# A change to a kernel

A Trainium2 kernel in raw Bass. Each change is traced through the code before it is run; then its result is given, and at the end why.

## The inputs

From the reference program:

~~~python
kernel_name = 'mk_gps_d2_gnn_r8_18c931'
~~~

The reference program's inputs, by name, type and shape:

~~~text
x: float32 [6250, 256]
src: int32 [100000]
dst: int32 [100000]
edge_weight: float32 [100000]
L0_gnn_W_l: float32 [256, 256]
L0_gnn_b_l: float32 [256]
L0_gnn_W_r: float32 [256, 256]
L0_gnn_b_r: float32 [256]
L0_gnn_att: float32 [8, 32]
L0_gnn_bias: float32 [256]
L0_mix_Wq: float32 [256, 256]
L0_mix_bq: float32 [256]
L0_mix_Wk: float32 [256, 256]
L0_mix_bk: float32 [256]
L0_mix_Wv: float32 [256, 256]
L0_mix_bv: float32 [256]
L0_mix_Wfc: float32 [256, 256]
L0_mix_bfc: float32 [256]
L0_ffn_Wg: float32 [256, 8]
L0_ffn_bg: float32 [8]
L0_ffn_W1: float32 [8, 256, 512]
L0_ffn_b1: float32 [8, 512]
L0_ffn_W2: float32 [8, 512, 256]
L0_ffn_b2: float32 [8, 256]
L1_gnn_W1: float32 [256, 64]
L1_gnn_b1: float32 [64]
L1_gnn_W2: float32 [64, 256]
L1_gnn_b2: float32 [256]
L1_mix_w_qkv: float32 [256, 768]
L1_mix_b_qkv: float32 [768]
L1_mix_kln_g: float32 [32]
L1_mix_kln_b: float32 [32]
L1_mix_vln_g: float32 [32]
L1_mix_vln_b: float32 [32]
L1_mix_w1: float32 [256, 256]
L1_mix_b1: float32 [256]
L1_mix_w2: float32 [256, 256]
L1_mix_b2: float32 [256]
L1_ffn_gate_w: float32 [256, 8]
L1_ffn_gate_b: float32 [8]
L1_ffn_w1: float32 [8, 256, 1024]
L1_ffn_b1: float32 [8, 1024]
L1_ffn_w2: float32 [8, 1024, 256]
L1_ffn_b2: float32 [8, 256]
~~~

## The kernel

This version passes the check below. Parts that the changes do not touch are left out, as marked.

~~~python
from contextlib import ExitStack
import numpy as np
import concourse.bass as bass
from concourse import mybir
ALU = mybir.AluOpType
ACT = mybir.ActivationFunctionType
AX = mybir.AxisListType
F32 = mybir.dt.float32
BF16 = mybir.dt.bfloat16
I32 = mybir.dt.int32
U32 = mybir.dt.uint32
P = 128
N = 6250
D = 256
E = 100000
H = 8
HC = D // H
KC = D // P
NB = (N + P - 1) // P
LAST = N - (NB - 1) * P
# ... lines 21 to 23 left out
GS = 8
# ... lines 25 to 30 left out
AW = D + H + 2
# ... lines 32 to 35 left out
EPS = 1e-5
SLOPE = 0.2
MH = 64
# ... lines 39 to 45 left out
FMAX = 3.4028234e38
# ... lines 47 to 49 left out
        self.eng, self.sem, self.base, self.n, self.first = eng, sem, 0, 0, 0
    def did(self, ins):
        ins.then_inc(self.sem, 1)
        self.n += 1
    def sync(self):
        self.eng.wait_ge(self.sem, self.base + self.n)
    def begin(self, per):
        self.first, self.per, self.n = self.base + self.n, per, 0
    def at(self, k):
        self.base, self.n = self.first + k * self.per, 0
# ... lines 60 to 66 left out
        for lag, work, n in stages:
# ... lines 68 to 70 left out
    last = min(n for _, _, n in stages) // unroll
# ... lines 72 to 82 left out
def at_least(k, n):
    return not isinstance(k, int) or k >= n
class Chip:
    pass
def end_stage(nc, m):
    nc.clear_and_free_semaphores(m.live)
    m.live.clear()
    nc.all_engine_barrier()
def edge_steps(nc, m, a):
    with ExitStack() as ctx:
        def sb(name, shape, dt=F32):
            return ctx.enter_context(nc.sbuf_tensor("es_" + name, shape, dt))
        def ps(name):
            return ctx.enter_context(nc.psum_tensor("es_" + name, [P, 512], F32))
# ... lines 97 to 123 left out
        bank = [ps(f"bank{i}") for i in range(4)]
# ... lines 125 to 127 left out
        rowsin, stored, floats = m.sem("es_rowsin"), m.sem("es_stored"), m.sem("es_floats")
        turned, turnedback, chain = m.sem("es_turned"), m.sem("es_turnedback"), m.sem("es_chain")
# ... lines 130 to 294 left out
def project_nodes(nc, m, a):
    with ExitStack() as ctx:
        def sb(name, shape, dt=F32):
            return ctx.enter_context(nc.sbuf_tensor("pn_" + name, shape, dt))
# ... lines 299 to 301 left out
        st = m.st
# ... lines 303 to 310 left out
        xn = sb("xn", [P, 2, D])
        xt = sb("xt", [P, 2, D])
        xls = sb("xls", [P, 2, LW])
        kv = sb("kv", [P, 2, 2 * D])
        bank = [ctx.enter_context(nc.psum_tensor(f"pn_bank{i}", [P, 512], F32)) for i in range(8)]
# ... lines 316 to 320 left out
        xt_stored, xl_stored = [s["xtst0"], s["xtst1"]], [s["xlst0"], s["xlst1"]]
# ... lines 322 to 379 left out
                def normalise(k, u, r):
                    if at_least(k, 2):
                        dve.wait_ge(s["xt_made"], k - 1)
                    xk = x[:, k, :] if isinstance(k, int) else x[:, bass.ds(k, 1), :].rearrange("p a d -> p (a d)")
                    nc.vector.tensor_scalar(xn[:, u, :], xk, m.mean[:, bass.ds(k, 1)], m.rstd[:, bass.ds(k, 1)],
                                            ALU.subtract, ALU.mult).then_inc(s["xn_ready"], 1)
# ... lines 386 to 405 left out
                def evacuate(k, u, r):
                    act.wait_ge(s["xt_made"], k + 1)
                    if at_least(k, 2):
                        act.wait_ge(s["kv_made"], k - 1)
                        act.wait_ge(xt_stored[u], 16 * r)
                    nc.scalar.copy(xt[:, u, :], xt_ps[u][:, 0:D]).then_inc(s["xt_ready"], 1)
# ... lines 412 to 425 left out
                def turn(k, u, r):
                    pe.wait_ge(s["xn_ready"], k + 1)
                    if at_least(k, 2):
                        pe.wait_ge(s["xt_ready"], k - 1)
                    for q in range(KC):
                        last = nc.tensor.transpose(xt_ps[u][:, q * P:(q + 1) * P], xn[:, u, q * P:(q + 1) * P], m.ident[:, :])
                    last.then_inc(s["xt_made"], 1)
# ... lines 433 to 453 left out
def score_edges(nc, m, a):
    with ExitStack() as ctx:
        def sb(name, shape, dt=F32):
            return ctx.enter_context(nc.sbuf_tensor("se_" + name, shape, dt))
        def ps(name, shape, dt=F32):
            return ctx.enter_context(nc.psum_tensor("se_" + name, shape, dt))
        GP = GS // 2
        HS = GS // 2
        idx = sb("idx", [P, 4, HS], U32)
# ... lines 463 to 474 left out
        landed, stored = [s[f"xj{u}"] for u in range(4)], [s[f"st{u}"] for u in range(4)]
        key = m.big1[:, 0:CL]
        table = m.xl_d.rearrange("b p d -> (b p) d")
        with nc.Block() as block:
            @block.gpsimd
            def _(pool):
                def gather(h, u, r):
# ... lines 482 to 485 left out
                    nc.gpsimd.tensor_copy(idx[:, u, :], m.src[:, bass.ds(h * HS, HS)]).then_inc(s["indexed"], 1)
                    pool.wait_ge(s["indexed"], h + 1)
                    pool.sem_inc(s["issued"], 1)
# ... lines 489 to 493 left out
            def _(sp):
# ... lines 495 to 497 left out
                def store(h, u, r):
                    sp.wait_ge(landed[u], 16 * HS * (r + 1))
                    sp.dma_start(m.xj_d[bass.ds(h, 1)].rearrange("a p n -> (a p) n"),
                                 half_of(u).rearrange("p k d -> p (k d)")).then_inc(stored[u], 16)
# ... lines 502 to 556 left out
            def _(pe):
# ... lines 558 to 578 left out
                def turn(q, v, r):
# ... lines 580 to 600 left out
def normalise_edges(nc, m, a):
    with ExitStack() as ctx:
        def sb(name, shape, dt=F32):
            return ctx.enter_context(nc.sbuf_tensor("ne_" + name, shape, dt))
# ... lines 605 to 608 left out
        bank = [ctx.enter_context(nc.psum_tensor(f"ne_bank{i}", [P, 512], F32)) for i in range(4)]
# ... lines 610 to 644 left out
                    V.tensor_copy(al[:, q * 512:(q + 1) * 512], bank[q % 4][:, :]).then_inc(s["back"], 1)
# ... lines 646 to 696 left out
            def _(act):
                act.wait_ge(s["w"], 1)
                nc.scalar.activation(lnw[:, :], lnw[:, :], ACT.Ln).then_inc(s["ln"], 1)
                for q in range(4):
                    act.wait_ge(s["exps"], q + 1)
                    o = slice(q * CL // 4, (q + 1) * CL // 4)
                    nc.scalar.activation(al[:, o], al[:, o], ACT.Exp).then_inc(s["exped"], 1)
# ... lines 704 to 727 left out
def aggregate_edges(nc, m, a):
    with ExitStack() as ctx:
        def sb(name, shape, dt=F32):
            return ctx.enter_context(nc.sbuf_tensor("ae_" + name, shape, dt))
        v = sb("v", [P, 3, GS, AW])
        oh = sb("oh", [P, 2, GS, P])
        bank = [ctx.enter_context(nc.psum_tensor(f"ae_bank{i}", [P, 512], F32)) for i in range(8)]
        acc = m.big1[:, 0:NB * AW].rearrange("p (b d) -> p b d", d=AW)
        m.acc = acc
# ... lines 737 to 746 left out
        with nc.Block() as block:
# ... lines 748 to 758 left out
            def _(act):
                def weights(g, w, r):
                    act.wait_ge(landed[w % 3], 32 * (2 * r + w // 3 + 1))
                    nc.scalar.copy(v[:, w % 3, :, D:LW], exps(g, 0, GS)).then_inc(s["ex_ready"], 1)
                pipeline(act, NG, U, (0, weights))
            @block.gpsimd
            def _(pool):
                def scale_high(g, w, r):
                    pool.wait_ge(landed[w % 3], 32 * (2 * r + w // 3 + 1))
                    x, ex = scaled(w % 3, g, LOW, GS)
                    nc.gpsimd.tensor_tensor(x, x, ex, ALU.mult).then_inc(s["high_ready"], 1)
                pipeline(pool, NG, U, (0, scale_high))
# ... lines 771 to 812 left out
def block_rows(table, k):
    return table[bass.ds(k, 1)].rearrange("a p d -> (a p) d")
def of_block(t, k):
    return t[:, bass.ds(k, 1), :].rearrange("p a d -> p (a d)")
def expert_weights0(nc, m, ctx):
# ... lines 818 to 823 left out
    m.b2_0 = ctx.enter_context(nc.sbuf_tensor("b2_0", [P, NE, D], F32))
# ... lines 825 to 835 left out
def finish_attention(nc, m, a):
    with ExitStack() as ctx:
        def sb(name, shape, dt=F32):
            return ctx.enter_context(nc.sbuf_tensor("fa_" + name, shape, dt))
# ... lines 840 to 846 left out
        xs, xt = sb("xs", [P, 4, D]), sb("xt", [P, 4, D])
        xb, ga = sb("xb", [P, 2, D]), sb("ga", [P, 2, D])
        bank = [ctx.enter_context(nc.psum_tensor(f"fa_bank{i}", [P, 512], F32)) for i in range(6)]
# ... lines 850 to 852 left out
        with nc.Block() as block:
# ... lines 854 to 889 left out
            def _(dve):
# ... lines 891 to 915 left out
                def combine(k, u, r):
                    rd = of_block(rden, k).unsqueeze(2).to_broadcast([P, H, HC])
                    if at_least(k, 2):
                        dve.wait_ge(s["gb_ready"], k - 1)
                    V.tensor_tensor(ga[:, u % 2, :].rearrange("p (h c) -> p h c", h=H),
                                    m.acc[:, bass.ds(k, 1), 0:D].rearrange("p a (h c) -> p (a h) c", h=H), rd,
                                    ALU.mult).then_inc(s["ga_ready"], 1)
# ... lines 923 to 926 left out
                def finish(k, u, r):
                    dve.wait_ge(s["gb_ready"], k + 1)
                    dve.wait_ge(s["mixed"], k + 1)
                    V.tensor_tensor(m.acc[:, bass.ds(k, 1), 0:D].rearrange("p a d -> p (a d)"), ga[:, u % 2, :], bank[u % 2][:, 0:D],
                                    ALU.add).then_inc(s["res_ready"], 1)
# ... lines 932 to 936 left out
            def _(act):
                act.wait_ge(s["sqrt_in"], 1)
                nc.scalar.activation(m.tmp1[:, :], m.tmp0[:, :], ACT.Sqrt).then_inc(s["sqrt"], 1)
# ... lines 940 to 975 left out
def route(nc, m, a, layer):
    with ExitStack() as ctx:
        def sb(name, shape, dt=F32):
            return ctx.enter_context(nc.sbuf_tensor(f"r{layer}_" + name, shape, dt))
        wg, bg = sb("wg", [P, KC, NE]), sb("bg", [P, NE])
        xn, xt = sb("xn", [P, 4, D]), sb("xt", [P, 4, D])
# ... lines 982 to 991 left out
        bank = [ctx.enter_context(nc.psum_tensor(f"r{layer}_bank{i}", [P, 512], F32)) for i in range(8)]
# ... lines 993 to 996 left out
        res = m.acc
        pairs = 2 - layer
        def rows_of(k):
            return res[:, bass.ds(k, 1), 0:D].rearrange("p a d -> p (a d)")
        with nc.Block() as block:
            @block.sync
            def _(sp):
                w, b = (("L0_ffn_Wg", "L0_ffn_bg"), ("L1_ffn_gate_w", "L1_ffn_gate_b"))[layer]
                sp.dma_start(wg[:, :, :], a[w].rearrange("(c p) n -> p c n", p=P)).then_inc(s["weights"], 16)
                sp.dma_start(bg[:, :], a[b].partition_broadcast(P)).then_inc(s["weights"], 16)
# ... lines 1007 to 1025 left out
                        nc.gpsimd.tensor_copy(didx[:, u, e, :], m.slots[:, e, bass.ds(g * 7, 7)]).then_inc(s["indexed"], 1)
                    pool.wait_ge(s["d_ready"], 7 * g + 7)
                    pool.sem_inc(s["issued"], 1)
                    pool.wait_ge(s["indexed"], pairs * (g + 1))
                    pool.sem_inc(s["issued"], 1)
# ... lines 1031 to 1039 left out
            def _(dve):
# ... lines 1041 to 1044 left out
                def normalise(k, u, r):
                    if at_least(k, 4):
                        dve.wait_ge(s["xt_made"], k - 3)
                    V.tensor_scalar(xn[:, u, :], rows_of(k), m.mean[:, bass.ds(k, 1)], m.rstd[:, bass.ds(k, 1)],
                                    ALU.subtract, ALU.mult).then_inc(s["xn_ready"], 1)
# ... lines 1050 to 1150 left out
            def _(act):
# ... lines 1152 to 1158 left out
                def evacuate(k, u, r):
                    act.wait_ge(s["xt_made"], k + 1)
                    if at_least(k, 4):
                        act.wait_ge(s["g_made"], k - 3)
                    nc.scalar.copy(xt[:, u, :], bank[u][:, 0:D]).then_inc(s["xt_ready"], 1)
# ... lines 1164 to 1169 left out
            def _(pe):
                def turn(k, u, r):
                    pe.wait_ge(s["xn_ready"], k + 1)
                    if at_least(k, 4):
                        pe.wait_ge(s["xt_ready"], k - 3)
                    for q in range(KC):
                        last = nc.tensor.transpose(bank[u][:, q * P:(q + 1) * P], xn[:, u, q * P:(q + 1) * P], m.ident[:, :])
                    last.then_inc(s["xt_made"], 1)
# ... lines 1178 to 1192 left out
def experts0(nc, m, a):
    with ExitStack() as ctx:
        def sb(name, shape, dt=F32):
            return ctx.enter_context(nc.sbuf_tensor("e0_" + name, shape, dt))
        FC = F0 // P
        w1, b1, w2, b2 = m.w1_0, m.b1_0, m.w2_0, m.b2_0
        xs, xt = sb("xs", [P, 2, D]), sb("xt", [P, 2, D])
        hb, hg, ht = sb("hb", [P, F0]), sb("hg", [P, F0]), sb("ht", [P, 2, F0])
        y = sb("y", [P, 2, D])
        bank = [ctx.enter_context(nc.psum_tensor(f"e0_bank{i}", [P, 512], F32)) for i in range(8)]
# ... lines 1203 to 1206 left out
        with nc.Block() as block:
            @block.sync
            def _(sp):
# ... lines 1210 to 1213 left out
                def store(j, u, r):
                    sp.wait_ge(s["y_ready"], j + 1)
                    sp.dma_start(m.y0_d[bass.ds(j * P, P), :], y[:, u, :]).then_inc(y_out[u], 16)
# ... lines 1217 to 1220 left out
            def _(dve):
                V = nc.vector
                bias1_e = []
                def bias1(j, u, r):
# ... lines 1225 to 1230 left out
                    V.tensor_tensor(hb[:, :], h_ps[u][:, :], of_block(b1, e), ALU.add).then_inc(s["hb_ready"], 1)
# ... lines 1232 to 1237 left out
                def bias2(j, u, r):
# ... lines 1239 to 1244 left out
                    V.tensor_tensor(y[:, u, :], y_ps[u][:, 0:D], of_block(b2, e), ALU.add).then_inc(s["y_ready"], 1)
                pipeline(dve, T0, 2, (0, bias1), (1, turned), (2, bias2))
            @block.scalar
            def _(act):
                def evacuate(j, u, r):
                    act.wait_ge(s["xt_made"], j + 1)
                    if at_least(j, 2):
                        act.wait_ge(s["h_made"], j - 1)
                    nc.scalar.copy(xt[:, u, :], xt_ps[u][:, 0:D]).then_inc(s["xt_ready"], 1)
# ... lines 1254 to 1260 left out
            def _(pe):
                def turn(j, u, r):
                    pe.wait_ge(x_in[u], 16 * (r + 1))
                    if at_least(j, 2):
                        pe.wait_ge(s["xt_ready"], j - 1)
                    for c in range(KC):
                        last = nc.tensor.transpose(xt_ps[u][:, c * P:(c + 1) * P], xs[:, u, c * P:(c + 1) * P], m.ident[:, :])
                    last.then_inc(s["xt_made"], 1)
                up_e = []
                def up(j, u, r):
# ... lines 1271 to 1273 left out
                    pe.wait_ge(s["xt_ready"], j + 1)
                    if at_least(j, 2):
                        pe.wait_ge(s["hb_ready"], j - 1)
                    for c in range(KC):
                        last = nc.tensor.matmul(h_ps[u][:, :], xt[:, u, c * P:(c + 1) * P], w1[:, c, bass.ds(e * F0, F0)],
                                                start=(c == 0), stop=(c == KC - 1))
                    last.then_inc(s["h_made"], 1)
                def turn_h(j, u, r):
# ... lines 1282 to 1284 left out
                    for c in range(FC):
                        last = nc.tensor.transpose(ht_ps[u][:, c * P:(c + 1) * P], hg[:, c * P:(c + 1) * P], m.ident[:, :])
                    last.then_inc(s["ht_made"], 1)
                down_e = []
                def down(j, u, r):
                    if u == 0:
                        down_e[:] = experts_of(nc, m, mybir.EngineType.PE, j, 2)
                    e = down_e[u]
                    pe.wait_ge(s["ht_ready"], j + 1)
                    if at_least(j, 2):
                        pe.wait_ge(s["y_ready"], j - 1)
                    for c in range(FC):
                        last = nc.tensor.matmul(y_ps[u][:, 0:D], ht[:, u, c * P:(c + 1) * P], w2[c][:, bass.ds(e * D, D)],
# ... lines 1298 to 1369 stand in the diff
            return ctx.enter_context(nc.sbuf_tensor(f"v{which}_" + name, shape, dt))
        NR = NG // 2
        idx, rows = sb("idx", [P, 4, GS], U32), sb("rows", [P, 2, GS, MH])
        oh = sb("oh", [P, 2, GS, P])
        xt = sb("xt", [P, D])
        bank = [ctx.enter_context(nc.psum_tensor(f"v{which}_bank{i}", [P, 512], F32)) for i in range(8)]
        s = {n: m.sem(f"v{which}_" + n) for n in "indexed issued in0 in1 oh_ready summed added zeroed xt_in weights".split()}
        landed = [s["in0"], s["in1"]]
        table = m.t_d.rearrange("b p n -> (b p) n")
        if which == 0:
# ... lines 1380 to 1382 left out
            var, std, rstd = sb("var", [P, 2, H]), sb("std", [P, 2, H]), sb("rstd", [P, 2, H])
            kn, vn = sb("kn", [P, KC, P + 1]), sb("vn", [P, D])
            s.update({n: m.sem("v0_" + n) for n in ("chain centred kv_made kvb_ready squared summed16 var_ready std_ready rstd_ready "
                                                    "kn_ready kv_used").split()})
            mixed = s["kv_made"]
        else:
            w2, b2 = sb("w2", [P, KC, D]), sb("b2", [P, D])
            ht, xb = sb("ht", [P, KC, P]), sb("xb", [P, D])
            s.update({n: m.sem("v1_" + n) for n in "ht_made ht_ready out_made xn_ready xb_ready mixed res_ready".split()})
            mixed = s["ht_made"]
        with nc.Block() as block:
            @block.gpsimd
            def _(pool):
                def copy_indices(g, w, r):
                    if at_least(g, 4):
                        pool.wait_ge(landed[w % 2], 16 * GS * (2 * r + w // 2 - 1))
                    nc.gpsimd.tensor_copy(idx[:, w, :], m.src[:, bass.ds(g * GS, GS)]).then_inc(s["indexed"], 1)
                def gather(g, w, r):
# ... lines 1401 to 1403 left out
                    pool.wait_ge(s["indexed"], g + 1)
                    pool.sem_inc(s["issued"], 1)
                    for k in range(GS):
                        nc.gpsimd.indirect_dma_start(rows[:, u, k, :], None, table,
                                                     bass.IndirectOffsetOnAxis(ap=idx[:, w, k:k + 1], axis=0)).then_inc(landed[u], 16)
                pipeline(pool, NG, 4, (0, copy_indices), (1, gather))
            @block.sync
            def _(sp):
                if which == 0:
                    w = a["L1_mix_w_qkv"].rearrange("(c p) (h t d) -> c t p h d", p=P, h=H, t=3)
                    b = a["L1_mix_b_qkv"].rearrange("(h t d) -> t h d", h=H, t=3)
                    for t in range(2):
                        for c in range(KC):
                            sp.dma_start(wkv[:, c, t, :, :], w[c, 1 + t]).then_inc(s["weights"], 16)
                        sp.dma_start(bkv[:, t, :, :], b[1 + t].partition_broadcast(P)).then_inc(s["weights"], 16)
                else:
                    sp.dma_start(w2[:, :, :], a["L1_mix_w2"].rearrange("(c p) n -> p c n", p=P)).then_inc(s["weights"], 16)
                    sp.dma_start(b2[:, :], a["L1_mix_b2"].partition_broadcast(P)).then_inc(s["weights"], 16)
                def load(k, u, r):
                    if at_least(k, 1):
                        sp.wait_ge(mixed, k)
                    sp.dma_start(xt[:, :], block_rows(m.xnt_d, k)).then_inc(s["xt_in"], 16)
                pipeline(sp, NB, 1, (0, load))
            @block.vector
            def _(dve):
# ... lines 1429 to 1431 left out
                if which == 0:
                    c = Chain(dve, s["chain"])
                    dve.wait_ge(s["weights"], 16 * 2 * (KC + 1))
# ... lines 1435 to 1464 left out
                def scale(k, u, r):
# ... lines 1466 to 1484 left out
                def normalise(k, u, r):
# ... lines 1486 to 1491 left out
                def finish(k, u, r):
# ... lines 1493 to 1496 left out
                    res = of_block(m.acc, k)[:, 0:D]
# ... lines 1498 to 1529 left out
            def _(pe):
# ... lines 1531 to 1539 left out
                def project(k, u, r):
# ... lines 1541 to 1582 left out
def fold_mixer(nc, m, a, bank):
    with ExitStack() as ctx:
        def sb(name, shape, dt=F32):
            return ctx.enter_context(nc.sbuf_tensor("fm_" + name, shape, dt))
        b1row = sb("b1row", [P, MH])
        wqt, w1 = sb("wqt", [P, KC, D]), sb("w1", [P, KC, D])
# ... lines 1589 to 1596 left out
        with nc.Block() as block:
# ... lines 1598 to 1619 left out
            def _(dve):
                V, c = nc.vector, Chain(dve, s["chain"])
                dve.wait_ge(s["weights"], 16 * (5 + 2 * (P // HC) + 1 + H))
                dinv = m.dinv[:, :].unsqueeze(2).to_broadcast([P, NB, MH])
# ... lines 1624 to 1644 left out
                V.scalar_tensor_tensor(m.table[:, :, :], m.agg[:, :, :], 0.0, dinv, ALU.max, ALU.mult).then_inc(s["table"], 1)
# ... lines 1646 to 1669 left out
def finish_convolution(nc, m, a):
    with ExitStack() as ctx:
        def sb(name, shape, dt=F32):
            return ctx.enter_context(nc.sbuf_tensor("fc_" + name, shape, dt))
        w2, ut, us = sb("w2", [MH + 1, D]), sb("ut", [MH + 1, 4, P]), sb("us", [P, 4, MH])
        bank = [ctx.enter_context(nc.psum_tensor(f"fc_bank{i}", [P, 512], F32)) for i in range(6)]
        s = {n: m.sem("fc_" + n) for n in "weights chain ones u_ready ut_made ut_ready made res_ready stat".split()}
        with nc.Block() as block:
            @block.sync
            def _(sp):
                sp.dma_start(w2[0:MH, :], a["L1_gnn_W2"]).then_inc(s["weights"], 16)
                sp.dma_start(w2[MH:MH + 1, :], a["L1_gnn_b2"].rearrange("(a n) -> a n", a=1)).then_inc(s["weights"], 16)
            @block.vector
            def _(dve):
# ... lines 1684 to 1687 left out
                def scale(k, u, r):
                    if at_least(k, 4):
                        dve.wait_ge(s["ut_made"], k - 3)
                    V.tensor_scalar(us[:, u, :], of_block(m.agg, k), m.dinv[:, bass.ds(k, 1)], None, ALU.mult).then_inc(s["u_ready"], 1)
                def finish(k, u, r):
                    dve.wait_ge(s["made"], k + 1)
                    res = of_block(m.acc, k)[:, 0:D]
                    V.scalar_tensor_tensor(res, bank[4 + u % 2][:, 0:D], 0.0, res, ALU.max, ALU.add).then_inc(s["res_ready"], 1)
# ... lines 1696 to 1700 left out
            def _(act):
                def evacuate(k, u, r):
                    act.wait_ge(s["ut_made"], k + 1)
                    if at_least(k, 4):
                        act.wait_ge(s["made"], k - 3)
                    nc.scalar.copy(ut[0:MH, u, :], bank[u][0:MH, 0:P]).then_inc(s["ut_ready"], 1)
                pipeline(act, NB, 4, (0, evacuate))
            @block.tensor
            def _(pe):
                def turn(k, u, r):
                    if at_least(k, 4):
                        pe.wait_ge(s["ut_ready"], k - 3)
                    pe.wait_ge(s["u_ready"], k + 1)
                    nc.tensor.matmul(bank[u][0:MH, 0:P], us[:, u, :], m.ident[:, :], start=True, stop=True).then_inc(s["ut_made"], 1)
                def project(k, u, r):
                    pe.wait_ge(s["ut_ready"], k + 1)
                    if at_least(k, 2):
                        pe.wait_ge(s["res_ready"], k - 1)
                    nc.tensor.matmul(bank[4 + u % 2][:, 0:D], ut[:, u, :], w2[:, :], start=True, stop=True).then_inc(s["made"], 1)
# ... lines 1720 to 1726 left out
def load_expert_weights1(eng, m, a, u, e, loaded):
    w1, w2 = weights1(m)
    eng.dma_start(w1[:, u, :, :], a["L1_ffn_w1"][bass.ds(e, 1)].rearrange("a (c p) f -> p (a c) f", p=P)).then_inc(loaded, 16)
    eng.dma_start(w2[:, u, :, :], a["L1_ffn_w2"][bass.ds(e, 1)].rearrange("a (f p) d -> p (a f) d", p=P)).then_inc(loaded, 16)
def experts1(nc, m, a):
    with ExitStack() as ctx:
        def sb(name, shape, dt=F32):
            return ctx.enter_context(nc.sbuf_tensor("e1_" + name, shape, dt))
        FC, UT = F1 // P, CT // 2
        UR = UT * P
        NU = 2 * NE
        w1, w2 = weights1(m)
        b1, b2 = sb("b1", [P, NE, FC]), sb("b2", [P, NE, D])
        b1e = sb("b1e", [P, 2, FC])
        xs, xt = sb("xs", [P, UT, D]), sb("xt", [P, KC, UR])
        ht, y = sb("ht", [P, FC, UR]), sb("y", [P, UT, D])
        bank = [ctx.enter_context(nc.psum_tensor(f"e1_bank{i}", [P, 512], F32)) for i in range(8)]
# ... lines 1744 to 1746 left out
        with nc.Block() as block:
            @block.sync
            def _(sp):
# ... lines 1750 to 1761 left out
                def store(j, v, r):
                    sp.wait_ge(s["y_ready"], UT * (j + 1))
                    sp.dma_start(m.y1_d[bass.ds(j * UR, UR), :].rearrange("(t p) d -> p t d", p=P), y[:, :, :]).then_inc(s["y_out"], 16)
# ... lines 1765 to 1767 left out
            def _(dve):
                V = nc.vector
                def turned(j, v, r):
                    dve.wait_ge(s["xt_made"], j + 1)
                    if at_least(j, 1):
                        dve.wait_ge(s["h_made"], FC * j)
# ... lines 1774 to 1777 left out
                    for q in range(KC):
                        V.tensor_copy(xt[:, q, :], xt_ps[q][:, :]).then_inc(s["xt_ready"], 1)
                def finish(j, v, r):
# ... lines 1781 to 1783 left out
                    for t in range(UT):
                        dve.wait_ge(s["y_made"], UT * j + t + 1)
                        V.tensor_tensor(y[:, t, :], y_ps[(UT * v + t) % 2][:, 0:D], of_block(b2, e), ALU.add).then_inc(s["y_ready"], 1)
# ... lines 1787 to 1789 left out
            def _(act):
                def relu(j, v, r):
                    if at_least(j, 1):
                        act.wait_ge(s["down"], j)
                    act.wait_ge(s["xt_ready"], KC * (j + 1))
                    for f in range(FC):
                        act.wait_ge(s["h_made"], FC * j + f + 1)
# ... lines 1797 to 1800 left out
            def _(pe):
                def turn(j, v, r):
                    pe.wait_ge(s["x_in"], 16 * (j + 1))
                    if at_least(j, 1):
                        pe.wait_ge(s["xt_ready"], KC * j)
                    for q in range(KC):
                        for t in range(UT):
                            last = nc.tensor.transpose(xt_ps[q][:, t * P:(t + 1) * P], xs[:, t, q * P:(q + 1) * P], m.ident[:, :])
                    last.then_inc(s["xt_made"], 1)
                def up(j, v, r):
# ... lines 1811 to 1813 left out
                    pe.wait_ge(s["xt_ready"], KC * (j + 1))
                    for f in range(FC):
                        if f >= 2 or at_least(j, 1):
                            pe.wait_ge(s["h_ready"], FC * j + f - 1)
                        for q in range(KC):
                            last = nc.tensor.matmul(h_ps[f % 2][:, :], w1[:, u, q, f * P:(f + 1) * P], xt[:, q, :],
                                                    start=(q == 0), stop=(q == KC - 1))
                        last.then_inc(s["h_made"], 1)
                def down(j, v, r):
                    u = v // 2
                    pe.wait_ge(s["h_ready"], FC * (j + 1))
                    for t in range(UT):
                        if t >= 2 or at_least(j, 1):
                            pe.wait_ge(s["y_ready"], UT * j + t - 1)
                        for f in range(FC):
                            last = nc.tensor.matmul(y_ps[(UT * v + t) % 2][:, 0:D], ht[:, f, t * P:(t + 1) * P], w2[:, u, f, :],
                                                    start=(f == 0), stop=(f == FC - 1))
# ... lines 1831 to 1848 stand in the diff
                def gather(g, u, r):
# ... lines 1850 to 1857 stand in the diff
                    pool.sem_inc(s["issued"], 1)
                    for i in range(G):
                        for e in range(pairs):
                            nc.gpsimd.indirect_dma_start(y[:, u, e, i, :], None, table,
                                                         bass.IndirectOffsetOnAxis(ap=idx[:, u, e, i:i + 1], axis=0))\
                                .then_inc(y_in[u], 16)
                pipeline(pool, NGR, 2, (0, gather))
            @block.vector
# ... lines 1866 to 1918 stand in the diff
        return ctx.enter_context(nc.sbuf_tensor(name, shape, dt))
    def dram(name, shape, dt=F32):
        return nc.dram_tensor(name, shape, dt).ap()
    m.live = []
    def sem(name):
        m.live.append(nc.alloc_semaphore(name=name))
        return m.live[-1]
    m.sem = sem
    m.src_p, m.dst_p, m.w_p = dram("src_p", [EP], I32), dram("dst_p", [EP], I32), dram("w_p", [EP])
    m.btab_d, m.key_d = dram("btab_d", [SPAD], I32), dram("key_d", [SPAD, P])
    m.xnt_d, m.xl_d = dram("xnt_d", [NB, P, D]), dram("xl_d", [NB, P, LW])
    m.ident, m.iota, m.ones = sb("ident", [P, P]), sb("iota", [P, P]), sb("ones", [P, P])
    m.btab = sb("btab", [1, SPAD], I32)
    m.src, m.dl = sb("src_steps", [P, SPAD], U32), sb("dl_steps", [P, SPAD])
    m.w = sb("w_steps", [P, SPAD])
    m.buf0_d, m.y0_d = dram("buf0_d", [T0 * P, D]), dram("y0_d", [T0 * P, D])
    m.buf1_d, m.y1_d = dram("buf1_d", [NE * CT * P, D]), dram("y1_d", [NE * CT * P, D])
    m.dinv, m.prob, m.st, m.e8 = sb("dinv", [P, NB]), sb("prob", [P, NB]), sb("st", [P, NB, 6]), sb("e8", [P, NE])
    m.slots, m.back, m.etab = sb("slots", [P, 2, NB], U32), sb("back", [P, 2, NB], U32), sb("etab", [1, T0], I32)
    m.xj_d = dram("xj_d", [2 * NG, P, GS // 2 * LW])
    m.ex = sb("ex", [P, NS * H])
    m.mean, m.rstd = sb("mean", [P, NB]), sb("rstd", [P, NB])
    m.tmp0, m.tmp1 = sb("tmp0", [P, NB]), sb("tmp1", [P, NB])
    m.atta = sb("atta", [P, KC, H])
    m.kvt, m.bd = sb("kvt", [P, KC, P]), sb("bd", [P, KC, P])
    m.t_d = dram("t_d", [NB, P, MH])
    m.m2, m.c2 = sb("m2", [P, KC, D]), sb("c2", [P, KC])
    m.big0, m.big1 = sb("big0", [P, 2 * CL]), sb("big1", [P, 2 * CL + 8])
    m.table = m.big0[:, 0:NB * MH].rearrange("p (b n) -> p b n", n=MH)
    m.agg = m.big0[:, NB * MH:2 * NB * MH].rearrange("p (b n) -> p b n", n=MH)
    return m
def build(nc, a, out):
    with ExitStack() as ctx:
        m = memory(nc, ctx)
        m.out = out
        edge_steps(nc, m, a)
        end_stage(nc, m)
        for stage in (project_nodes, score_edges, normalise_edges, aggregate_edges, finish_attention):
            stage(nc, m, a)
            end_stage(nc, m)
        with ExitStack() as ffn:
            expert_weights0(nc, m, ffn)
            route(nc, m, a, 0)
# ... lines 1962 to 1970 stand in the diff
            end_stage(nc, m)
        finish_convolution(nc, m, a)
        end_stage(nc, m)
        route(nc, m, a, 1)
# ... lines 1975 to 1981 stand in the diff
    for name, turned in TURNED.items():
        arrays[turned] = np.ascontiguousarray(np.asarray(inputs[name]).T)
    qkv = np.asarray(inputs["L1_mix_w_qkv"]).reshape(D, H, 3 * HC)
    arrays["WqT1"] = np.ascontiguousarray(qkv[:, :, 0:HC].reshape(D, D).T)
    return arrays
def kernel(**inputs):
    import concourse.bacc as bacc
    from concourse.bass_utils import run_bass_kernel_spmd
    nc = bacc.Bacc("TRN2", target_bir_lowering=False, num_devices=1)
    arrays = laid_out(inputs)
    a = {n: nc.dram_tensor("in_" + n, v.shape, mybir.dt.from_np(v.dtype), kind="ExternalInput").ap() for n, v in arrays.items()}
    out = nc.dram_tensor("out", (N, D), F32, kind="ExternalOutput").ap()
# ... lines 1994 to 1996 left out
~~~

## The check

Each version is built for the chip and then run in the instruction-level simulator with its race detector on. The run must end, and the outputs must be finite and agree with the reference within bounds. A version can fail by a data race, a semaphore race, a deadlock, NaN or inf, wrong values, a read of memory that it has not written, or a refusal by the build. The simulator fills memory that was never written with NaN and refuses most reads of bytes that still belong to an earlier tile.

## Change 1, to the kernel above

~~~diff
--- before.py
+++ after.py
@@ -1298,72 +1298,141 @@
                                                 start=(c == 0), stop=(c == FC - 1))
                     last.then_inc(s["y_made"], 1)
                 pipeline(pe, T0, 2, (0, turn), (2, up), (4, down), (3, turn_h))
-def start_layer1(nc, m, a):
+def combine_and_project(nc, m, a):
     with ExitStack() as ctx:
         def sb(name, shape, dt=F32):
-            return ctx.enter_context(nc.sbuf_tensor("s1_" + name, shape, dt))
+            return ctx.enter_context(nc.sbuf_tensor("cp_" + name, shape, dt))
+        G = 7
+        NGR = NB // G
+        idx = sb("idx", [P, 2, 2, G], U32)
+        y = sb("y", [P, 2, 2, G, D])
         w1 = sb("w1", [P, KC, MH])
-        xn, xt = sb("xn", [P, 4, D]), sb("xt", [P, 4, D])
-        bank = [ctx.enter_context(nc.psum_tensor(f"s1_bank{i}", [P, 512], F32)) for i in range(6)]
-        s = {n: m.sem("s1_" + n) for n in "weights chain var std xn_ready xt_made xt_ready xts0 xts1 xts2 xts3 h_made t_ready stored".split()}
-        xt_stored = [s[f"xts{u}"] for u in range(4)]
+        xn, xt = sb("xn", [P, G, D]), sb("xt", [P, G, D])
+        bank = [ctx.enter_context(nc.psum_tensor(f"cp_bank{i}", [P, 512], F32)) for i in range(6)]
+        s = {n: m.sem("cp_" + n) for n in ("indexed issued y0 y1 used stat chain weights var std xn_ready xt_made xt_ready "
+                                           "xt_stored h_made t_ready stored").split()}
+        y_in = [s["y0"], s["y1"]]
+        def group(t, g):
+            return t[:, bass.ds(g * G, G)]
         with nc.Block() as block:
+            @block.gpsimd
+            def _(pool):
+                def gather(g, u, r):
+                    if at_least(g, 2):
+                        pool.wait_ge(y_in[u], 16 * G * 2 * r)
+                        pool.wait_ge(s["used"], g - 1)
+                    for e in range(2):
+                        nc.gpsimd.tensor_copy(idx[:, u, e, :], m.back[:, e, bass.ds(g * G, G)]).then_inc(s["indexed"], 1)
+                    pool.wait_ge(s["indexed"], 2 * (g + 1))
+                    pool.sem_inc(s["issued"], 1)
+                    for i in range(G):
+                        for e in range(2):
+                            nc.gpsimd.indirect_dma_start(y[:, u, e, i, :], None, m.y0_d,
+                                                         bass.IndirectOffsetOnAxis(ap=idx[:, u, e, i:i + 1], axis=0))\
+                                .then_inc(y_in[u], 16)
+                pipeline(pool, NGR, 2, (0, gather))
             @block.sync
             def _(sp):
                 sp.dma_start(w1[:, :, :], a["L1_gnn_W1"].rearrange("(c p) n -> p c n", p=P)).then_inc(s["weights"], 16)
-                def store(k, u, r):
-                    sp.wait_ge(s["xt_ready"], k + 1)
-                    sp.dma_start(block_rows(m.xnt_d, k), xt[:, u, :]).then_inc(xt_stored[u], 16)
-                pipeline(sp, NB, 4, (0, store))
-                sp.wait_ge(s["t_ready"], NB)
-                sp.dma_start(m.t_d.rearrange("b p n -> p b n"), m.table[:, :, :]).then_inc(s["stored"], 16)
-                sp.wait_ge(s["stored"], 16)
-                for u in range(4):
-                    sp.wait_ge(xt_stored[u], 16 * ((NB + 3 - u) // 4))
+                def store(g, u, r):
+                    sp.wait_ge(s["xt_ready"], G * (g + 1))
+                    sp.dma_start(m.xnt_d[bass.ds(g * G, G)].rearrange("b p d -> p b d"), xt[:, :, :]).then_inc(s["xt_stored"], 16)
+                    sp.wait_ge(s["t_ready"], G * (g + 1))
+                    sp.dma_start(m.t_d[bass.ds(g * G, G)].rearrange("b p n -> p b n"), m.table[:, bass.ds(g * G, G), :])\
+                        .then_inc(s["stored"], 16)
+                pipeline(sp, NGR, 2, (0, store))
+                sp.wait_ge(s["xt_stored"], 16 * NGR)
+                sp.wait_ge(s["stored"], 16 * NGR)
             @block.vector
             def _(dve):
+                V = nc.vector
                 c = Chain(dve, s["chain"])
-                finish_stats(dve, None, 0, nc, m, m.st, c, s["var"], s["std"])
-                def normalise(k, u, r):
-                    if at_least(k, 4):
-                        dve.wait_ge(s["xt_made"], k - 3)
-                    nc.vector.tensor_scalar(xn[:, u, :], of_block(m.acc, k)[:, 0:D], m.mean[:, bass.ds(k, 1)],
-                                            m.rstd[:, bass.ds(k, 1)], ALU.subtract, ALU.mult).then_inc(s["xn_ready"], 1)
-                def scale(k, u, r):
-                    dve.wait_ge(s["h_made"], k + 1)
-                    nc.vector.tensor_scalar(of_block(m.table, k), bank[4 + u % 2][:, 0:MH], m.dinv[:, bass.ds(k, 1)], None,
-                                            ALU.mult).then_inc(s["t_ready"], 1)
-                pipeline(dve, NB, 4, (0, normalise), (5, scale))
+                c.begin(10)
+                def combine(g, u, r):
+                    dve.wait_ge(y_in[u], 16 * G * 2 * (r + 1))
+                    c.at(g)
+                    y0, res = y[:, u, 0, :, :], m.acc[:, bass.ds(g * G, G), 0:D]
+                    c.did(V.tensor_tensor(y0, y0, y[:, u, 1, :, :], ALU.add))
+                    c.sync()
+                    V.tensor_tensor(res, res, y0, ALU.add).then_inc(s["used"], 1)
+                    dve.wait_ge(s["used"], g + 1)
+                    for i in range(G):
+                        last = V.bn_stats(of_block(m.st, g * G + i), of_block(m.acc, g * G + i)[:, 0:D])
+                    c.did(last)
+                    c.sync()
+                    st = m.st[:, bass.ds(g * G, G), :]
+                    mean, rstd, tmp0, tmp1 = (group(t, g) for t in (m.mean, m.rstd, m.tmp0, m.tmp1))
+                    c.did(V.tensor_tensor(tmp0, st[:, :, 1], st[:, :, 4], ALU.subtract))
+                    c.did(V.tensor_tensor(tmp1, st[:, :, 2], st[:, :, 5], ALU.add))
+                    c.did(V.tensor_tensor(mean, st[:, :, 1], st[:, :, 4], ALU.add))
+                    c.sync()
+                    c.did(V.tensor_tensor(tmp0, tmp0, tmp0, ALU.mult))
+                    c.did(V.tensor_scalar(mean, mean, 0.5, None, ALU.mult))
+                    c.sync()
+                    c.did(V.scalar_tensor_tensor(tmp0, tmp0, D / 4.0, tmp1, ALU.mult, ALU.add))
+                    c.sync()
+                    V.tensor_scalar(tmp0, tmp0, 1.0 / D, EPS, ALU.mult, ALU.add).then_inc(s["var"], 1)
+                    dve.wait_ge(s["std"], g + 1)
+                    c.did(V.reciprocal(rstd, tmp1))
+                    c.sync()
+                    for i in range(G):
+                        k = g * G + i
+                        if at_least(g, 1):
+                            dve.wait_ge(s["xt_made"], k - (G - 1))
+                        last = V.tensor_scalar(xn[:, i, :], of_block(m.acc, k)[:, 0:D], m.mean[:, bass.ds(k, 1)],
+                                               m.rstd[:, bass.ds(k, 1)], ALU.subtract, ALU.mult).then_inc(s["xn_ready"], 1)
+                    dve.wait_ge(s["xn_ready"], G * (g + 1))
+                    c.did(V.tensor_copy(tmp0, tmp0))
+                def scale(g, u, r):
+                    for i in range(G):
+                        k = g * G + i
+                        dve.wait_ge(s["h_made"], k + 1)
+                        V.tensor_scalar(of_block(m.table, k), bank[4 + i % 2][:, 0:MH], m.dinv[:, bass.ds(k, 1)], None,
+                                        ALU.mult).then_inc(s["t_ready"], 1)
+                pipeline(dve, NGR, 2, (0, combine), (1, scale))
             @block.scalar
             def _(act):
-                finish_stats(None, act, 1, nc, m, m.st, None, s["var"], s["std"])
-                def evacuate(k, u, r):
-                    act.wait_ge(s["xt_made"], k + 1)
-                    if at_least(k, 4):
-                        act.wait_ge(s["h_made"], k - 3)
-                        act.wait_ge(xt_stored[u], 16 * r)
-                    nc.scalar.copy(xt[:, u, :], bank[u][:, 0:D]).then_inc(s["xt_ready"], 1)
-                pipeline(act, NB, 4, (0, evacuate))
+                def finish(g, u, r):
+                    act.wait_ge(s["var"], g + 1)
+                    nc.scalar.activation(group(m.tmp1, g), group(m.tmp0, g), ACT.Sqrt).then_inc(s["std"], 1)
+                    for i in range(G):
+                        k = g * G + i
+                        act.wait_ge(s["xt_made"], k + 1)
+                        if at_least(g, 1):
+                            act.wait_ge(s["h_made"], k - (G - 1))
+                            if i == 0:
+                                act.wait_ge(s["xt_stored"], 16 * g)
+                        nc.scalar.copy(xt[:, i, :], bank[i % 4][:, 0:D]).then_inc(s["xt_ready"], 1)
+                pipeline(act, NGR, 2, (0, finish))
             @block.tensor
             def _(pe):
-                def turn(k, u, r):
+                def turn(g, i):
+                    k = g * G + i
                     pe.wait_ge(s["xn_ready"], k + 1)
-                    if at_least(k, 4):
-                        pe.wait_ge(s["xt_ready"], k - 3)
+                    if at_least(g, 1) or i >= 3:
+                        pe.wait_ge(s["xt_ready"], k - 2)
                     for q in range(KC):
-                        last = nc.tensor.transpose(bank[u][:, q * P:(q + 1) * P], xn[:, u, q * P:(q + 1) * P], m.ident[:, :])
+                        last = nc.tensor.transpose(bank[i % 4][:, q * P:(q + 1) * P], xn[:, i, q * P:(q + 1) * P], m.ident[:, :])
                     last.then_inc(s["xt_made"], 1)
-                def project(k, u, r):
-                    if not at_least(k, 1):
-                        pe.wait_ge(s["weights"], 16)
+                def project(g, i):
+                    k = g * G + i
                     pe.wait_ge(s["xt_ready"], k + 1)
-                    if at_least(k, 2):
+                    if i >= 2:
                         pe.wait_ge(s["t_ready"], k - 1)
+                    elif at_least(g, 1):
+                        pe.wait_ge(s["t_ready"], k)
                     for q in range(KC):
-                        last = nc.tensor.matmul(bank[4 + u % 2][:, 0:MH], xt[:, u, q * P:(q + 1) * P], w1[:, q, :],
+                        last = nc.tensor.matmul(bank[4 + i % 2][:, 0:MH], xt[:, i, q * P:(q + 1) * P], w1[:, q, :],
                                                 start=(q == 0), stop=(q == KC - 1))
                     last.then_inc(s["h_made"], 1)
-                pipeline(pe, NB, 4, (0, turn), (3, project))
+                def work(g, u, r):
+                    for i in range(G + 2):
+                        if i < G:
+                            turn(g, i)
+                        if i >= 2:
+                            project(g, i - 2)
+                pe.wait_ge(s["weights"], 16)
+                pipeline(pe, NGR, 2, (0, work))
 def convolve(nc, m, a, which):
     with ExitStack() as ctx:
         def sb(name, shape, dt=F32):
@@ -1831,18 +1900,18 @@
                         last.then_inc(s["y_made"], 1)
                     nc.tensor.transpose(xt_ps[0][0:1, 0:P], m.ident[:, 0:1], m.ident[:, :]).then_inc(s["down"], 1)
                 pipeline(pe, NU, 4, (1, up), (0, turn), (1, down))
-def combine_experts(nc, m, a, layer):
+def combine_experts1(nc, m, a):
     with ExitStack() as ctx:
         def sb(name, shape, dt=F32):
-            return ctx.enter_context(nc.sbuf_tensor(f"c{layer}_" + name, shape, dt))
-        pairs, G = 2 - layer, 7
+            return ctx.enter_context(nc.sbuf_tensor("c1_" + name, shape, dt))
+        pairs, G = 1, 7
         NGR = NB // G
         idx = sb("idx", [P, 2, pairs, G], U32)
         y = sb("y", [P, 2, pairs, G, D])
         consts, bad = sb("consts", [P, 3]), sb("bad", [P, 3, G, D], mybir.dt.uint8)
-        s = {n: m.sem(f"c{layer}_" + n) for n in "indexed issued y0 y1 used stat chain out0 out1".split()}
+        s = {n: m.sem("c1_" + n) for n in "indexed issued y0 y1 used stat chain out0 out1".split()}
         y_in, out_done = [s["y0"], s["y1"]], [s["out0"], s["out1"]]
-        table = (m.y0_d, m.y1_d)[layer]
+        table = m.y1_d
         with nc.Block() as block:
             @block.gpsimd
             def _(pool):
@@ -1850,8 +1919,7 @@
                     if at_least(g, 2):
                         pool.wait_ge(y_in[u], 16 * G * pairs * r)
                         pool.wait_ge(s["used"], g - 1)
-                        if layer:
-                            pool.wait_ge(out_done[u], 16 * r)
+                        pool.wait_ge(out_done[u], 16 * r)
                     for e in range(pairs):
                         nc.gpsimd.tensor_copy(idx[:, u, e, :], m.back[:, e, bass.ds(g * G, G)]).then_inc(s["indexed"], 1)
                     pool.wait_ge(s["indexed"], pairs * (g + 1))
@@ -1866,53 +1934,40 @@
             def _(dve):
                 V = nc.vector
                 c = Chain(dve, s["chain"])
-                if layer:
-                    for i, v in enumerate((0.0, 10000.0, -10000.0)):
-                        c.did(V.memset(consts[:, i:i + 1], v))
-                    c.sync()
-                    c.begin(7)
-                else:
-                    c.begin(1)
+                for i, v in enumerate((0.0, 10000.0, -10000.0)):
+                    c.did(V.memset(consts[:, i:i + 1], v))
+                c.sync()
+                c.begin(7)
                 def combine(g, u, r):
                     dve.wait_ge(y_in[u], 16 * G * pairs * (r + 1))
                     c.at(g)
                     yk, res = y[:, u, 0, :, :], m.acc[:, bass.ds(g * G, G), 0:D]
-                    if layer:
-                        c.did(V.tensor_tensor(yk, yk, m.prob[:, bass.ds(g * G, G)].unsqueeze(2).to_broadcast([P, G, D]), ALU.mult))
+                    c.did(V.tensor_tensor(yk, yk, m.prob[:, bass.ds(g * G, G)].unsqueeze(2).to_broadcast([P, G, D]), ALU.mult))
+                    c.sync()
+                    c.did(V.tensor_tensor(bad[:, 0], yk, yk, ALU.not_equal))
+                    c.did(V.tensor_scalar(bad[:, 1], yk, FMAX, None, ALU.is_gt))
+                    c.did(V.tensor_scalar(bad[:, 2], yk, -FMAX, None, ALU.is_lt))
+                    for i in range(3):
                         c.sync()
-                        c.did(V.tensor_tensor(bad[:, 0], yk, yk, ALU.not_equal))
-                        c.did(V.tensor_scalar(bad[:, 1], yk, FMAX, None, ALU.is_gt))
-                        c.did(V.tensor_scalar(bad[:, 2], yk, -FMAX, None, ALU.is_lt))
-                        for i in range(3):
-                            c.sync()
-                            dve.sem_inc(s["issued"], 1)
-                            c.did(V.copy_predicated(yk, bad[:, i], consts[:, i:i + 1].unsqueeze(2).to_broadcast([P, G, D])))
-                        c.sync()
-                        V.tensor_tensor(yk, res, yk, ALU.add).then_inc(s["used"], 1)
+                        dve.sem_inc(s["issued"], 1)
+                        c.did(V.copy_predicated(yk, bad[:, i], consts[:, i:i + 1].unsqueeze(2).to_broadcast([P, G, D])))
+                    c.sync()
+                    V.tensor_tensor(yk, res, yk, ALU.add).then_inc(s["used"], 1)
+                pipeline(dve, NGR, 2, (0, combine))
+            @block.sync
+            def _(sp):
+                def store(g, u, r):
+                    sp.wait_ge(s["used"], g + 1)
+                    if isinstance(g, int) and g == NGR - 1:
+                        b = (NB - 1) * P
+                        sp.dma_start(m.out[g * G * P:b, :].rearrange("(b p) d -> p b d", p=P), y[:, u, 0, 0:G - 1, :]).then_inc(out_done[u], 16)
+                        sp.dma_start(m.out[b:N, :], y[0:LAST, u, 0, G - 1, :]).then_inc(out_done[u], 16)
                     else:
-                        c.did(V.tensor_tensor(yk, yk, y[:, u, 1, :, :], ALU.add))
-                        c.sync()
-                        V.tensor_tensor(res, res, yk, ALU.add).then_inc(s["used"], 1)
-                        dve.wait_ge(s["used"], g + 1)
-                        for i in range(G):
-                            last = V.bn_stats(of_block(m.st, g * G + i), of_block(m.acc, g * G + i)[:, 0:D])
-                        last.then_inc(s["stat"], 1)
-                pipeline(dve, NGR, 2, (0, combine))
-            if layer:
-                @block.sync
-                def _(sp):
-                    def store(g, u, r):
-                        sp.wait_ge(s["used"], g + 1)
-                        if isinstance(g, int) and g == NGR - 1:
-                            b = (NB - 1) * P
-                            sp.dma_start(m.out[g * G * P:b, :].rearrange("(b p) d -> p b d", p=P), y[:, u, 0, 0:G - 1, :]).then_inc(out_done[u], 16)
-                            sp.dma_start(m.out[b:N, :], y[0:LAST, u, 0, G - 1, :]).then_inc(out_done[u], 16)
-                        else:
-                            sp.dma_start(m.out[bass.ds(g * G * P, G * P), :].rearrange("(b p) d -> p b d", p=P), y[:, u, 0, :, :])\
-                                .then_inc(out_done[u], 16)
-                    pipeline(sp, NGR, 2, (0, store))
-                    sp.wait_ge(out_done[0], 16 * (NGR // 2 + 2))
-                    sp.wait_ge(out_done[1], 16 * (NGR // 2))
+                        sp.dma_start(m.out[bass.ds(g * G * P, G * P), :].rearrange("(b p) d -> p b d", p=P), y[:, u, 0, :, :])\
+                            .then_inc(out_done[u], 16)
+                pipeline(sp, NGR, 2, (0, store))
+                sp.wait_ge(out_done[0], 16 * (NGR // 2 + 2))
+                sp.wait_ge(out_done[1], 16 * (NGR // 2))
 def memory(nc, ctx):
     m = Chip()
     def sb(name, shape, dt=F32):
@@ -1962,9 +2017,7 @@
             end_stage(nc, m)
             experts0(nc, m, a)
             end_stage(nc, m)
-        combine_experts(nc, m, a, 0)
-        end_stage(nc, m)
-        start_layer1(nc, m, a)
+        combine_and_project(nc, m, a)
         end_stage(nc, m)
         for which in range(2):
             convolve(nc, m, a, which)
@@ -1975,7 +2028,7 @@
         end_stage(nc, m)
         experts1(nc, m, a)
         end_stage(nc, m)
-        combine_experts(nc, m, a, 1)
+        combine_experts1(nc, m, a)
 TURNED = {"L0_gnn_W_l": "W_lT", "L0_gnn_W_r": "W_rT", "L0_mix_Wk": "WkT", "L0_mix_Wv": "WvT", "L0_mix_Wfc": "WfcT"}
 def laid_out(inputs):
     arrays = {n: np.ascontiguousarray(v) for n, v in inputs.items() if n not in ("L0_mix_Wk", "L0_mix_Wv", "L0_mix_Wfc")}
~~~

### Trace

1. Hunks in diff order.
   - `start_layer1` becomes `combine_and_project`: new `idx`, `y` [P,2,2,7,256], `w1`, `xn`/`xt` [P,7,256], and six PSUM banks (0-3 for turns, 4-5 for projection).
   - Pool: gather moved in from the old `combine_experts`, on semaphores `y0`/`y1`, `used`, `indexed`.
   - SP: per-group stores of `xt` into `m.xnt_d` and of `m.table` into `m.t_d`.
   - DVE: `combine` (sum, statistics, normalise, `c.begin(10)`) and `scale` at lag 1.
   - ACT: `finish` (Sqrt, then seven evacuations).
   - PE: `work`, which interleaves `turn` and `project` inside a group.
   - `combine_experts` becomes `combine_experts1`, with the `layer` branches resolved to 1.
   - `build` calls the new names, and one `end_stage` disappears with the merged stage.

2. Constants: N = 6250 gives NB = 49, G = 7, NGR = 7, with k = 7g + i running 0..48. Each `[P, 512]` F32 tensor is 2 KiB, one bank, so six banks of eight are used.

3. Space: `y` is 2·2·7·256·4 = 57344 bytes and was already that size in the old combine for two pairs. `xn` and `xt` are 7168 each against 4096 before. The total also needs SPAD and CL, whose lines are left out, so no sum is formed.

4. Chain arithmetic in `combine`. The `did` calls are: y0 add 1; last bn_stats 2; tmp0, tmp1 and mean 3-5; tmp0 square and mean half 6-7; scalar_tensor_tensor 8; reciprocal 9; tensor_copy 10. That is ten, equal to `c.begin(10)`. `at(g)` sets the base to 10g, so group 1's first sync waits for 11, group 6's for 61. The count agrees.

5. Gather. For g = 2, u = 0, r = 1 the Pool waits `y_in[0]` ≥ 16·7·2·1 = 224, the full count of group 0, and `used` ≥ 1. `combine(0)` waits for the same 224 before reading. `used` fires on the instruction that reads `y0` last, and the preceding add is closed by `c.sync()`. Slot reuse is ordered.

6. Sqrt handshake. `var` is raised by the write of tmp0, ACT waits `var` ≥ g+1 and writes tmp1, and DVE waits `std` ≥ g+1 before `reciprocal`. DVE's use of the old tmp1 was synced through the scalar_tensor_tensor before `var`. The bytes are ordered. What this handshake costs is that DVE's group g cannot pass until ACT has reached `finish(g)`.

7. Turn banks. In a group the banks are 0,1,2,3,0,1,2. Turn k = 4 reuses bank 0 from k = 0 and needs `xt_ready` ≥ 1; it waits for 2. For g = 1, i = 0, k = 7, bank 0 was last used by k = 4 and needs 5; `pe.wait_ge(s["xt_ready"], k - 2)` gives 5. At i = 3 bank 3 was last used seven blocks earlier. The bank rotation is covered.

8. Projection banks. `bank[4 + i % 2]`: within a group i = 2 follows i = 0 in bank 4, needing `t_ready` ≥ k-1. Across a group i = 0 follows i = 6 in bank 4, needing ≥ k, and i = 1 follows i = 5 of the earlier group (k-3), over-covered by k. No bank conflict appears. These waits do make PE depend on `scale` in the same group: k = 2 waits `t_ready` ≥ 1.

9. When can `scale(0)` run? DVE has `pipeline(dve, NGR, 2, (0, combine), (1, scale))`. The inner lines of `pipeline` are partly left out; one of the visible ones is `for lag, work, n in stages:`. The call in `experts1`, `(1, up), (0, turn), (1, down)`, needs up(j-1) before down(j-1), so a reversed list is ruled out, and listing order is what the loop shows. DVE's order is then combine(0), combine(1), scale(0), combine(2), scale(1).

10. PE in `work(0)`, by hand:
    - i = 0: turn 0.
    - i = 1: turn 1.
    - i = 2: turn 2, project 0 (`xt_ready` ≥ 1, no `t_ready` wait).
    - i = 3: turn 3 (`xt_ready` ≥ 1), project 1 (`xt_ready` ≥ 2).
    - i = 4: turn 4 (`xt_ready` ≥ 2), project 2: `xt_ready` ≥ 3, then `pe.wait_ge(s["t_ready"], k - 1)` with k = 2, so `t_ready` ≥ 1.
    
    At that point `xt_made` is 5 and `h_made` is 2.

11. ACT in `finish(0)`: it issues Sqrt after `var` ≥ 1, then copies k = 0..4 as `xt_made` reaches 1..5. At i = 5 it waits `xt_made` ≥ 6. That needs turn 5, which PE issues after project 2. ACT stops there with `std` = 1 and `xt_ready` = 5.

12. DVE: combine(0) completes, since its normalises carry no `xt_made` wait at g = 0, leaving `xn_ready` = 7. combine(1) needs gather 1, which Pool issues freely. It runs sum and statistics, raises `var` to 2, then meets `dve.wait_ge(s["std"], g + 1)` with g = 1: `std` ≥ 2. Only `finish(1)` gives the second increment, and ACT is still in `finish(0)`. The only writer of `t_ready`, `scale`, stands behind this wait.

13. Is there another source that breaks the cycle? `t_ready` is incremented only in `scale`, `xt_made` only in `turn`, `std` only in `finish`. The cycle is DVE (`std` ≥ 2) → ACT (`xt_made` ≥ 6) → PE (`t_ready` ≥ 1) → DVE. No timing opens it. Past `std`, combine(1) would meet `xt_made` ≥ 6 at k = 12 as well, a second edge of the same cycle.

14. SP: `store(0)` waits `xt_ready` ≥ 7, while the count rests at 5, so it joins the blocked engines without contributing a release.

15. Remaining places. `w1` is awaited once by PE before the pipeline. `xt` reuse waits on `h_made` ≥ k-6 and `xt_stored` ≥ 16g. `xn` reuse waits `xt_made` ≥ k-6, the exact last reader. In `combine_experts1` the layer-1 arms are kept: seven `did` calls per group against `c.begin(7)`, `out_done[u]` ≥ 16r before reuse, and final counts 16·5 and 16·3. Group 6 adds 32 on slot 0 after three groups of 16, total 80. That matches.

16. Forecast: the operands and bank rotations look sound, and no race is met earlier. The three-engine wait in group 0 is certain once `pipeline` runs stages as listed. The remaining doubt is the unseen lines of `pipeline`: an order that ran `scale(0)` before `combine(1)` would release it. The expected first failure is a deadlock.

Verdict before the run: it deadlocks (chance of passing: 5 in 100).

### Result

The version deadlocked.

~~~text
DeadlockException: Deadlock detected!
simulate(): machine quiescent with 17 timeline(s) still parked — deadlock:
  Core 0: ACT waits for PE, PE waits for DVE, DVE waits for ACT.
  The program has branches, so an instruction said to be still to come may never run.
  Core 0: ACT is stuck at I-10477 (TensorCopy, kernel.py:1405): cp_xt_made (Sem111) is 5 and must be >= 6. PE I-10694 (Matmult, kernel.py:1415) would add 1, but comes 4 instructions after I-10689, where PE is stuck; 29 more instructions would add to it.
  Core 0: PE is stuck at I-10689 (Matmult, kernel.py:1425): cp_t_ready (Sem115) is 0 and must be >= 1. DVE I-10155 (TensorScalarPtr, kernel.py:1390) would add 1, but comes 10 instructions after I-10136, where DVE is stuck; 48 more instructions would add to it.
  Core 0: DVE is stuck at I-10136 (Reciprocal, kernel.py:1376): cp_std (S
~~~

## Trying a fix

Step 12 found this with steps 10 and 11: ACT rests at `cp_xt_made` 5 of 6, PE at `cp_t_ready` 0 of 1, and DVE at `Reciprocal` on `cp_std`, where the message is cut. Running `scale(g)` before `combine(g + 1)` supplies the missing `t_ready`.

~~~diff
--- before.py
+++ after.py
@@ -1390,5 +1390,5 @@
                         V.tensor_scalar(of_block(m.table, k), bank[4 + i % 2][:, 0:MH], m.dinv[:, bass.ds(k, 1)], None,
                                         ALU.mult).then_inc(s["t_ready"], 1)
-                pipeline(dve, NGR, 2, (0, combine), (1, scale))
+                pipeline(dve, NGR, 2, (0, combine), (0, scale))
             @block.scalar
             def _(act):
~~~

After `combine(0)` DVE enters `scale(0)`, which needs only `h_made` from turns and projections of group 0, whose seven `xn_ready` counts already stand. PE and ACT can then finish the group before `combine(1)` asks for `std` of 2. The chain stays at ten per group, and no buffer is added. The risk is a race or space fault hidden so far, or a left-out line of `pipeline`; both look small. Chance of passing: 87 in 100.

The patched version passed the check.

The patched version passed, though it was not run on a chip. The run confirms that `(0, combine), (0, scale)` breaks the cycle, and it showed no hidden race or space fault. The patch cures the fault. It gives up the lag of `scale` behind the next group's `combine`, and keeps the merged stage. Listing `(1, scale)` before `(0, combine)` would give DVE the same order; no run tested that.

## Why change 1 failed

Each engine's waits stand in its own program order, so a wait can never pass when every increment that could meet it lies behind that wait, on its own engine or through the waits of others. Here `scale(0)` stood behind DVE's wait for `std` of 2, which `finish(1)` alone could meet. ACT could not leave `finish(0)` without turn 5 of PE, and PE held turn 5 behind its wait for the first count of `scale(0)`. The code shows this. Before the change `finish_stats` stood ahead of the pipelines, so no Sqrt handshake stood between blocks. The Trainium skill's page "Debugging Trainium Hangs" lists an unsatisfiable set of semaphore waits as a cause of hangs, so a chip would hang too (not run).

The trace in hindsight. The forecast was right, for the true cause. Step 12 decided it, on the counts of steps 10 and 11.

Step 3 has a false number: 2·2·7·256·4 is 28672 bytes, not 57344. It is right that `y` keeps the size it had in the old combine for two pairs, and the forecast does not rest on the number. Recounted, these hold: ten `did` calls, waits 11 and 61, `xt_made` ≥ 6 at k = 12, `out_done` totals 80 and 48.

Step 9 rested on left-out lines of `pipeline`. It inferred the stage order from the `experts1` call. DVE stuck at the Reciprocal, with `scale` still to come, settles that order, and so the doubt left open in step 16.

To carry over. When two stages are merged so that engines hand over once per group, expand each engine's order with the pipeline lags. Where a wait inside a group needs a stage that another engine issues only after its work for the next group, check that this work can finish without anything that comes after the wait.
